# Start-up rescheduling in the ViT tower kernel: feed-forward weight loads moved to the sync queue, image shifts issued one slot earlier, and stack-row setup, weight-set build and routing-weight scaling moved to other slots

A Trainium2 kernel in raw Bass, reviewed for correctness before it was run.

## The reference

~~~python
import numpy as np
import jax
import jax.numpy as jnp
def _softmax(x, axis=-1):
    return jax.nn.softmax(x, axis=axis)
def _gelu(x):
    return jax.nn.gelu(x, approximate=True)
def _silu(x):
    return jax.nn.silu(x)
def _sigmoid(x):
    return jax.nn.sigmoid(x)
def _layernorm(x, axis=-1, eps=1e-05):
    m = jnp.mean(x, axis=axis, keepdims=True)
    v = jnp.var(x, axis=axis, keepdims=True)
    return (x - m) / jnp.sqrt(v + eps)
def _scatter_add(tgt, idx, src, axis=0):
    return tgt.at[idx].add(src)
def _segment_sum(src, seg, n):
    return jax.ops.segment_sum(src, seg, n)
kernel_name = 'mk_vit_tower_d1_tok_img512_r4_0f24f9'
def setup_inputs(seed: int=0):
    np.random.seed(seed)
    _w = jnp.asarray
    def _rec_inputs():
        import jax
        import jax.numpy as jnp
        _rk = jax.random.key(seed)
        x = -0.000121822 + 0.999869 * jax.random.normal(jax.random.fold_in(_rk, 1), (64, 3, 196, 196), jnp.float32)
        return x
    x = _rec_inputs()
    def _L0_tok_setup():
        import jax, jax.numpy as jnp
        import numpy as np
        B, C, H, N_P, HID = (64, 3, 196, 14, 128)
        P = H // N_P
        IN_DIM = C * P * P
        SEQ = N_P * N_P + 1
        def sinusoidal_position(length, d):
            pos = jnp.arange(length, dtype=jnp.float32)[:, None]
            i = jnp.arange(d)[None, :]
            angle = pos / jnp.power(10000.0, (2 * (i // 2)).astype(jnp.float32) / d)
            return jnp.where(i % 2 == 0, jnp.sin(angle), jnp.cos(angle)).astype(jnp.float32)
        key = jax.random.key(seed)
        k_img, k_w, k_b, k_tok = jax.random.split(key, 4)
        img = jax.random.normal(k_img, (B, C, H, H), dtype=jnp.float32)
        W = jax.random.normal(k_w, (HID, IN_DIM), dtype=jnp.float32) / np.sqrt(IN_DIM)
        b = jax.random.normal(k_b, (HID,), dtype=jnp.float32) * 0.01
        token = jax.random.uniform(k_tok, (1, HID), dtype=jnp.float32)
        pos = sinusoidal_position(SEQ, HID)
        return {'img': img, 'W': W, 'b': b, 'token': token, 'pos': pos}
    _L0_tok_all = _L0_tok_setup()
    _L0_tok_in = {k: v for k, v in _L0_tok_all.items() if k in ('W', 'b', 'token', 'pos')}
    del _L0_tok_all
    def _L0_attn_setup():
        import jax, jax.numpy as jnp
        import numpy as np
        from jax import lax
        DIM = 128
        BATCH = 8
        SEQ = 512
        LR = 0.1
        DECAY = 0.9
        def _reference_tuple_inner(x, Wk, bk, Wv, bv, Wq, bq, Wo, bo):
            B, S, D = x.shape
            k = x @ Wk + bk
            v = x @ Wv + bv
            q = x @ Wq + bq
            state0 = jnp.zeros((B, D, D), dtype=x.dtype)
            def step(state, kvq):
                k_t, v_t, q_t = kvq
                mem = jnp.einsum('bd,bde->be', q_t, state)
                new_state = DECAY * state + LR * jnp.einsum('bd,be->bde', k_t, v_t)
                return (new_state, mem)
            kT = jnp.swapaxes(k, 0, 1)
            vT = jnp.swapaxes(v, 0, 1)
            qT = jnp.swapaxes(q, 0, 1)
            final_state, mems = lax.scan(step, state0, (kT, vT, qT))
            outputs = jnp.swapaxes(mems, 0, 1)
            out = outputs @ Wo + bo
            return (out, final_state)
        key = jax.random.key(seed)
        ks = jax.random.split(key, 5)
        scale = DIM ** (-0.5)
        return {'x': jax.random.normal(ks[0], (BATCH, SEQ, DIM), dtype=jnp.float32), 'Wk': jax.random.normal(ks[1], (DIM, DIM), dtype=jnp.float32) * scale, 'bk': jnp.zeros((DIM,), dtype=jnp.float32), 'Wv': jax.random.normal(ks[2], (DIM, DIM), dtype=jnp.float32) * scale, 'bv': jnp.zeros((DIM,), dtype=jnp.float32), 'Wq': jax.random.normal(ks[3], (DIM, DIM), dtype=jnp.float32) * scale, 'bq': jnp.zeros((DIM,), dtype=jnp.float32), 'Wo': jax.random.normal(ks[4], (DIM, DIM), dtype=jnp.float32) * scale, 'bo': jnp.zeros((DIM,), dtype=jnp.float32)}
    _L0_attn_all = _L0_attn_setup()
    _L0_attn_in = {k: v for k, v in _L0_attn_all.items() if k in ('Wk', 'bk', 'Wv', 'bv', 'Wq', 'bq', 'Wo', 'bo')}
    del _L0_attn_all
    def _L0_ffn_setup():
        import jax, jax.numpy as jnp
        import numpy as np
        D_MODEL = 128
        N_HEADS = 8
        KV_OPTS = (8, 4, 1)
        D_K = D_MODEL // N_HEADS
        def gqa(x, wq, wk, wv, wo, n_kv):
            B, S, _ = x.shape
            groups = N_HEADS // n_kv
            q = (x @ wq).reshape(B, S, N_HEADS, D_K).transpose(0, 2, 1, 3)
            k = (x @ wk).reshape(B, S, n_kv, D_K).transpose(0, 2, 1, 3)
            v = (x @ wv).reshape(B, S, n_kv, D_K).transpose(0, 2, 1, 3)
            k = jnp.repeat(k, groups, axis=1)
            v = jnp.repeat(v, groups, axis=1)
            scores = jnp.einsum('bhqd,bhkd->bhqk', q, k) / jnp.sqrt(jnp.float32(D_K))
            attn = jax.nn.softmax(scores, axis=-1)
            out = jnp.einsum('bhqk,bhkd->bhqd', attn, v)
            out = out.transpose(0, 2, 1, 3).reshape(B, S, D_MODEL)
            return out @ wo
        key = jax.random.key(seed)
        ks = jax.random.split(key, 32)
        it = iter(ks)
        s = 0.02
        inp = {'x': jax.random.normal(next(it), (64, 256, D_MODEL), dtype=jnp.float32)}
        inp['r_w1'] = jax.random.normal(next(it), (D_MODEL, D_MODEL // 4), jnp.float32) * s
        inp['r_b1'] = jnp.zeros((D_MODEL // 4,), jnp.float32)
        inp['r_w2'] = jax.random.normal(next(it), (D_MODEL // 4, len(KV_OPTS)), jnp.float32) * s
        inp['r_b2'] = jnp.zeros((len(KV_OPTS),), jnp.float32)
        for i, nkv in enumerate(KV_OPTS):
            inp[f'wq{i}'] = jax.random.normal(next(it), (D_MODEL, D_MODEL), jnp.float32) * s
            inp[f'wk{i}'] = jax.random.normal(next(it), (D_MODEL, nkv * D_K), jnp.float32) * s
            inp[f'wv{i}'] = jax.random.normal(next(it), (D_MODEL, nkv * D_K), jnp.float32) * s
            inp[f'wo{i}'] = jax.random.normal(next(it), (D_MODEL, D_MODEL), jnp.float32) * s
        return inp
    _L0_ffn_all = _L0_ffn_setup()
    _L0_ffn_in = {k: v for k, v in _L0_ffn_all.items() if k in ('r_w1', 'r_b1', 'r_w2', 'r_b2', 'wq0', 'wk0', 'wv0', 'wo0', 'wq1', 'wk1', 'wv1', 'wo1', 'wq2', 'wk2', 'wv2', 'wo2')}
    del _L0_ffn_all
    return {'x': x, 'L0_tok_W': _L0_tok_in['W'], 'L0_tok_b': _L0_tok_in['b'], 'L0_tok_token': _L0_tok_in['token'], 'L0_tok_pos': _L0_tok_in['pos'], 'L0_attn_Wk': _L0_attn_in['Wk'], 'L0_attn_bk': _L0_attn_in['bk'], 'L0_attn_Wv': _L0_attn_in['Wv'], 'L0_attn_bv': _L0_attn_in['bv'], 'L0_attn_Wq': _L0_attn_in['Wq'], 'L0_attn_bq': _L0_attn_in['bq'], 'L0_attn_Wo': _L0_attn_in['Wo'], 'L0_attn_bo': _L0_attn_in['bo'], 'L0_ffn_r_w1': _L0_ffn_in['r_w1'], 'L0_ffn_r_b1': _L0_ffn_in['r_b1'], 'L0_ffn_r_w2': _L0_ffn_in['r_w2'], 'L0_ffn_r_b2': _L0_ffn_in['r_b2'], 'L0_ffn_wq0': _L0_ffn_in['wq0'], 'L0_ffn_wk0': _L0_ffn_in['wk0'], 'L0_ffn_wv0': _L0_ffn_in['wv0'], 'L0_ffn_wo0': _L0_ffn_in['wo0'], 'L0_ffn_wq1': _L0_ffn_in['wq1'], 'L0_ffn_wk1': _L0_ffn_in['wk1'], 'L0_ffn_wv1': _L0_ffn_in['wv1'], 'L0_ffn_wo1': _L0_ffn_in['wo1'], 'L0_ffn_wq2': _L0_ffn_in['wq2'], 'L0_ffn_wk2': _L0_ffn_in['wk2'], 'L0_ffn_wv2': _L0_ffn_in['wv2'], 'L0_ffn_wo2': _L0_ffn_in['wo2']}
def reference(x, L0_tok_W, L0_tok_b, L0_tok_token, L0_tok_pos, L0_attn_Wk, L0_attn_bk, L0_attn_Wv, L0_attn_bv, L0_attn_Wq, L0_attn_bq, L0_attn_Wo, L0_attn_bo, L0_ffn_r_w1, L0_ffn_r_b1, L0_ffn_r_w2, L0_ffn_r_b2, L0_ffn_wq0, L0_ffn_wk0, L0_ffn_wv0, L0_ffn_wo0, L0_ffn_wq1, L0_ffn_wk1, L0_ffn_wv1, L0_ffn_wo1, L0_ffn_wq2, L0_ffn_wk2, L0_ffn_wv2, L0_ffn_wo2):
    import jax
    import jax.numpy as jnp
    def _L0_tok_ref(img, W, b, token, pos):
        import jax, jax.numpy as jnp
        import numpy as np
        B, C, H, N_P, HID = (64, 3, 196, 14, 128)
        P = H // N_P
        IN_DIM = C * P * P
        SEQ = N_P * N_P + 1
        def sinusoidal_position(length, d):
            pos = jnp.arange(length, dtype=jnp.float32)[:, None]
            i = jnp.arange(d)[None, :]
            angle = pos / jnp.power(10000.0, (2 * (i // 2)).astype(jnp.float32) / d)
            return jnp.where(i % 2 == 0, jnp.sin(angle), jnp.cos(angle)).astype(jnp.float32)
        Bn = img.shape[0]
        patches = img.reshape(Bn, C, N_P, P, N_P, P)
        patches = patches.transpose(0, 2, 4, 1, 3, 5).reshape(Bn, N_P * N_P, IN_DIM)
        tokens = jnp.einsum('bsd,hd->bsh', patches, W) + b
        cls = jnp.broadcast_to(token[None, :, :], (Bn, 1, HID))
        out = jnp.concatenate([cls, tokens], axis=1) + pos
        return out
    def _L0_attn_ref(x, Wk, bk, Wv, bv, Wq, bq, Wo, bo):
        import jax, jax.numpy as jnp
        import numpy as np
        from jax import lax
        DIM = 128
        BATCH = 8
        SEQ = 512
        LR = 0.1
        DECAY = 0.9
        def _reference_tuple_inner(x, Wk, bk, Wv, bv, Wq, bq, Wo, bo):
            B, S, D = x.shape
            k = x @ Wk + bk
            v = x @ Wv + bv
            q = x @ Wq + bq
            state0 = jnp.zeros((B, D, D), dtype=x.dtype)
            def step(state, kvq):
                k_t, v_t, q_t = kvq
                mem = jnp.einsum('bd,bde->be', q_t, state)
                new_state = DECAY * state + LR * jnp.einsum('bd,be->bde', k_t, v_t)
                return (new_state, mem)
            kT = jnp.swapaxes(k, 0, 1)
            vT = jnp.swapaxes(v, 0, 1)
            qT = jnp.swapaxes(q, 0, 1)
            final_state, mems = lax.scan(step, state0, (kT, vT, qT))
            outputs = jnp.swapaxes(mems, 0, 1)
            out = outputs @ Wo + bo
            return (out, final_state)
        return _reference_tuple_inner(x, Wk, bk, Wv, bv, Wq, bq, Wo, bo)[0]
    def _L0_ffn_ref(x, r_w1, r_b1, r_w2, r_b2, wq0, wk0, wv0, wo0, wq1, wk1, wv1, wo1, wq2, wk2, wv2, wo2):
        import jax, jax.numpy as jnp
        import numpy as np
        D_MODEL = 128
        N_HEADS = 8
        KV_OPTS = (8, 4, 1)
        D_K = D_MODEL // N_HEADS
        def gqa(x, wq, wk, wv, wo, n_kv):
            B, S, _ = x.shape
            groups = N_HEADS // n_kv
            q = (x @ wq).reshape(B, S, N_HEADS, D_K).transpose(0, 2, 1, 3)
            k = (x @ wk).reshape(B, S, n_kv, D_K).transpose(0, 2, 1, 3)
            v = (x @ wv).reshape(B, S, n_kv, D_K).transpose(0, 2, 1, 3)
            k = jnp.repeat(k, groups, axis=1)
            v = jnp.repeat(v, groups, axis=1)
            scores = jnp.einsum('bhqd,bhkd->bhqk', q, k) / jnp.sqrt(jnp.float32(D_K))
            attn = jax.nn.softmax(scores, axis=-1)
            out = jnp.einsum('bhqk,bhkd->bhqd', attn, v)
            out = out.transpose(0, 2, 1, 3).reshape(B, S, D_MODEL)
            return out @ wo
        routing_input = x.mean(axis=1)
        logits = jax.nn.relu(routing_input @ r_w1 + r_b1) @ r_w2 + r_b2
        sel = jnp.argmax(jax.nn.softmax(logits, axis=-1), axis=-1)
        params = [(wq0, wk0, wv0, wo0), (wq1, wk1, wv1, wo1), (wq2, wk2, wv2, wo2)]
        out = jnp.zeros_like(x)
        for i, nkv in enumerate(KV_OPTS):
            yi = gqa(x, *params[i], nkv)
            mask = (sel == i)[:, None, None]
            out = jnp.where(mask, yi, out)
        return out
    h = _L0_tok_ref(x, L0_tok_W, L0_tok_b, L0_tok_token, L0_tok_pos)
    h = h + _L0_attn_ref(_layernorm(h, axis=-1), L0_attn_Wk, L0_attn_bk, L0_attn_Wv, L0_attn_bv, L0_attn_Wq, L0_attn_bq, L0_attn_Wo, L0_attn_bo)
    h = h + _L0_ffn_ref(_layernorm(h, axis=-1), L0_ffn_r_w1, L0_ffn_r_b1, L0_ffn_r_w2, L0_ffn_r_b2, L0_ffn_wq0, L0_ffn_wk0, L0_ffn_wv0, L0_ffn_wo0, L0_ffn_wq1, L0_ffn_wk1, L0_ffn_wv1, L0_ffn_wo1, L0_ffn_wq2, L0_ffn_wk2, L0_ffn_wv2, L0_ffn_wo2)
    return h
_drawn_inputs = setup_inputs
def setup_inputs(seed=0):
    import zlib
    import numpy as np
    out = dict(_drawn_inputs(seed))
    spreads = {'L0_attn_bk': (0.0, 0.1),
     'L0_attn_bv': (0.0, 0.1),
     'L0_attn_bq': (0.0, 0.1),
     'L0_attn_bo': (0.0, 0.295),
     'L0_ffn_r_b1': (0.0, 0.8),
     'L0_ffn_r_b2': (0.0, 0.8)}
    factors = {'L0_ffn_wq2': 8.0, 'L0_ffn_wk2': 8.0, 'L0_ffn_wv2': 8.0, 'L0_ffn_wo2': 8.0}
    for name, (base, spread) in spreads.items():
        noise = np.random.default_rng([zlib.crc32(name.encode()), seed]).standard_normal(out[name].shape)
        drawn = base * np.exp(spread * noise) if base else spread * noise
        out[name] = jnp.asarray(drawn.astype(out[name].dtype))
    for name, factor in factors.items():
        out[name] = (out[name] * factor).astype(out[name].dtype)
    return out
~~~

## The kernel before

This version passed the check below.

Parts that the change does not touch are left out, as marked.

~~~python
from contextlib import ExitStack
import concourse.bass as bass
from concourse import mybir
B, C, H, P, D = 64, 3, 196, 14, 128
N = H // P
S = N * N + 1
T = (S + 1) // 2
SP = 2 * T
IN = C * P * P
HEADS, DK = 8, 16
KV = (8, 4, 1)
ROWS = C * P
SHIFTS = 3
STEPS = (P + SHIFTS - 1) // SHIFTS
KROWS = SHIFTS * ROWS
LR, DECAY, EPS = 0.1, 0.9, 1e-05
RING = 16
PEEL = 32
BATCH = 4
SPLIT = 4
BIAS_ROW = SPLIT * DK + 2
CHUNK = 2 * SP
# ... lines 23 to 25 left out
ALU = mybir.AluOpType
ACT = mybir.ActivationFunctionType
AX = mybir.AxisListType
# ... lines 29 to 50 left out
def two(ap):
    return ap.rearrange("p (t e) -> p t e", t=2)
def column(of):
    return of.rearrange("(d a) -> d a", a=1)
def keys(kt):
    return T if kt == 0 else S - T
SHIFTED, PATCHED, TURNED, ADDED, ROUTED = 2, 3, 4, 5, 9
PROJECTED, STACKED, MAXED, TOPPED, MIXING, ENDING, STORED = 10, 11, 12, 13, 14, 15, 16
IMGS, TURNS = 4, 8
def tower(nc, ins, out):
    with ExitStack() as ctx:
        sb = lambda name, shape, dt=F32: ctx.enter_context(nc.sbuf_tensor(name, shape, dt))
        sem = lambda name: ctx.enter_context(nc.semaphore(name))
        image = ins["x"]
        ident = sb("ident", [128, 128])
        w_rows, w_perm = sb("w_rows", [128, IN]), sb("w_perm", [128, STEPS, 128])
# ... lines 67 to 78 left out
        eps, ones = sb("eps", [T, 2]), sb("ones", [T, 2])
        r_w1, r_b1 = sb("r_w1", [D, D // 4]), sb("r_b1", [D // 4, 1])
        r_w1_mean, r_w2, r_b2 = sb("r_w1_mean", [D, D // 4]), sb("r_w2", [D // 4, len(KV)]), sb("r_b2", [1, len(KV)])
        raw = [[sb(f"raw{i}{k}", [D, D if k in "qo" else n * DK]) for k in ("qk" if n == HEADS else "qkv")]
               for i, n in enumerate(KV)]
        sets = sb("sets", [D, len(KV) * 4 * D])
        img = [sb(f"img{j}", [KROWS, N * H]) for j in range(IMGS)]
        cols = [sb(f"cols{j}", [KROWS, STEPS, SP]) for j in range(2)]
# ... lines 87 to 98 left out
        sums = sb("sums", [D, TURNS])
        hidden, logits = sb("hidden", [D // 4, BATCH]), sb("logits", [1, BATCH, len(KV)])
        best, total, rtotal = (sb(x, [1, BATCH]) for x in ("best", "total", "rtotal"))
        less, e = sb("less", [1, BATCH, len(KV)]), sb("e", [1, BATCH, len(KV)])
        chance = sb("chance", [1, BATCH, len(KV)])
        best12, not0, is2, is2_1, chosen = (sb(x, [1, BATCH]) for x in ("best12", "not0", "is2", "is2_1", "chosen"))
        choice = sb("choice", [1, RING], I32)
# ... lines 106 to 108 left out
        qk = [sb(f"qk{j}", [D, 4, SP], F32R) for j in range(2)]
        stack = [sb(f"stack{j}", [BIAS_ROW + 2, HEADS, 2, SP], F32R) for j in range(4)]
        v_ones = [sb(f"v_ones{j}", [T, 2, HEADS, 2 * DK]) for j in range(2)]
        top = sb("top", [T, 2, HEADS])
        top_halves = sb("top_halves", [T, 2, 128])
        top_rows = [sb(f"top_rows{j}", [2 * HEADS, SP], F32R) for j in range(2)]
        prob = sb("prob", [T, 8, CHUNK])
        mix = sb("mix", [D, 2, SP])
# ... lines 117 to 119 left out
        ps = ctx.enter_context(nc.psum_tensor("ps", [128, 8, 512], F32))
        M0, E0, MIX, CX, CY, CZ = 0, 2, 4, 5, 6, 7
        w_rows_in, tok_in, attn_in, ffn_in = sem("w_rows_in"), sem("tok_in"), sem("attn_in"), sem("ffn_in")
        pool_step, dve_step, pe_step, dve_inner = sem("pool_step"), sem("dve_step"), sem("pe_step"), sem("dve_inner")
        w_tok_ready, add_ready, mask_ready, w_kq_ready, w_vo_ready = (
# ... lines 125 to 131 left out
        cols_ready, patches_done, h0_ready, stats1_done, mv1_done = (
            sem(x) for x in ("cols_ready", "patches_done", "h0_ready", "stats1_done", "mv1_done"))
        var1_done, rstd1_done, scaled1_done, shift1_done, norm1_done, kept = (
            sem(x) for x in ("var1_done", "rstd1_done", "scaled1_done", "shift1_done", "norm1_done", "kept"))
        turned1, x1t_ready, z_done, z_ready, scores_done, att_ready = (
            sem(x) for x in ("turned1", "x1t_ready", "z_done", "z_ready", "scores_done", "att_ready"))
# ... lines 138 to 155 left out
        IMG_DMAS, SHIFT_DMAS, STACK_DMAS = 16 * C, 16 * (SHIFTS - 1), 16 * SPLIT
        block = ctx.enter_context(nc.Block())
        def batch_of(b):
            return b.round * (RING // BATCH) + b.ring // BATCH + 1
        @block.sync
        def _(sp):
            sp.dma_start(w_rows[:, :], ins["L0_tok_W"]).then_inc(w_rows_in, 16)
            sp.wait_ge(img_padded, IMGS)
            def shift(b):
                place = img[b.ring % IMGS]
                sp.wait_ge(img_in[b.ring % IMGS], IMG_DMAS * b.use(IMGS))
                for g in range(1, SHIFTS):
                    width = N * H - g * STEPS
                    sp.dma_start(place[g::SHIFTS, 0:width],
                                 place[0::SHIFTS, g * STEPS:N * H]).then_inc(img_shifted[b.ring % IMGS], 16)
            def stack_up(b):
                sp.wait_ge(lo_ready, b.i + 1)
                if b.has(4):
                    sp.wait_ge(e_done, 8 * b.i - 24)
                if b.ring < 4 and not b.has(4):
                    sp.wait_ge(stack_set, 4)
                for s, (q_half, k_half) in enumerate(((0, 2), (0, 3), (1, 2), (1, 3))):
                    sp.dma_start(stack[b.ring % 4][s:SPLIT * DK:SPLIT, :, :, :].bitcast(F32),
                                 qk[b.ring % 2][:, q_half:k_half + 1:k_half - q_half, :].bitcast(F32)
                                 ).then_inc(stacked[b.ring % 4], 16)
            def store(b):
                sp.wait_ge(h2_ready, b.i + 1)
                for t in range(2):
                    sp.dma_start(out[bass.ds(b.i, 1), t * T:t * T + keys(t), :].rearrange("a s e -> (a s) e"),
                                 h1[b.ring][0:keys(t), t, :]).then_inc(stored[b.ring], 16)
            def bias_rows(b):
                sp.wait_ge(top_ready, b.i + 1)
                sp.dma_start(stack[b.ring % 4][BIAS_ROW:BIAS_ROW + 2, :, 0, :].bitcast(F32),
                             top_rows[b.ring % 2][:, :].bitcast(F32)).then_inc(top_in[b.ring % 4], 16)
            def load(b):
                if b.has(IMGS):
                    sp.wait_ge(cols_ready, b.i - IMGS + 1)
                for c in range(C):
                    src = image[bass.ds(b.i, 1), c, :, :].rearrange("a (i p) w -> (a p) i w", p=P)
                    r0 = SHIFTS * P * c
                    sp.dma_start(img[b.ring % IMGS][r0:r0 + SHIFTS * P:SHIFTS, 0:N * H].rearrange("p (i w) -> p i w", w=H),
                                 src).then_inc(img_in[b.ring % IMGS], 16)
            def slot(n):
                plan = [(shift, n.back(SHIFTED)), (stack_up, n.back(STACKED)), (store, n.back(STORED)),
                        (bias_rows, n.back(TOPPED)), (load, n)]
                for step, b in plan:
                    if b.exists():
                        step(b)
            run_slots(sp, slot, STORED)
            for j in range(RING):
                sp.wait_ge(stored[j], 32 * B // RING)
        @block.gpsimd
        def _(pool):
            nc.gpsimd.memset(ident[:, :], 0.0).then_inc(pool_step, 1)
            nc.gpsimd.iota(steps_i[:, 0:2], pattern=[[T, 2]], base=0, channel_multiplier=1).then_inc(pool_step, 1)
            nc.gpsimd.iota(steps_i[:, 2:3], pattern=[[0, 1]], base=-1, channel_multiplier=-1).then_inc(pool_step, 1)
            nc.gpsimd.memset(decay[:, :], DECAY).then_inc(pool_step, 1)
            nc.gpsimd.memset(causal[:, :], LR).then_inc(pool_step, 1)
            nc.gpsimd.memset(eps[:, :], EPS)
            nc.gpsimd.memset(ones[:, :], 1.0)
            nc.gpsimd.memset(half[:, :], -0.5).then_inc(half_ready, 1)
            pool.wait_ge(pool_step, 5)
            nc.gpsimd.affine_select(out=ident[:, :], in_=ident[:, :], compare_op=ALU.not_equal, fill=1.0, base=0,
                                    pattern=[[-1, 128]], channel_multiplier=1).then_inc(pool_step, 1)
            nc.gpsimd.tensor_copy(steps_f[:, :], steps_i[:, :]).then_inc(pool_step, 1)
            nc.gpsimd.affine_select(out=causal[:, :], in_=causal[:, :], compare_op=ALU.is_ge, fill=0.0,
                                    base=-1, pattern=[[1, SP]], channel_multiplier=-1).then_inc(pool_step, 1)
            pool.wait_ge(pool_step, 8)
            nc.gpsimd.tensor_tensor(powers[:, :], decay[:, :], steps_f[:, :], ALU.pow).then_inc(pool_step, 1)
            pool.wait_ge(half_ready, 1)
            def set_stack_rows():
                pool.wait_ge(kept, 1)
                for j in range(4):
                    nc.gpsimd.memset(stack[j][SPLIT * DK:, :, 0, :].bitcast(F32), 0.0)
                    nc.gpsimd.memset(stack[j][SPLIT * DK:, :, 1, :].bitcast(F32), 1.0).then_inc(stack_set, 1)
                pool.wait_ge(stack_set, 4)
            def build_sets():
                pool.wait_ge(ffn_in, 16 * 16)
                for i, n in enumerate(KV):
                    rep = HEADS // n
                    set_of = sets[:, i * 4 * D:(i + 1) * 4 * D].rearrange("p (w e) -> p w e", w=4)
                    nc.gpsimd.tensor_copy(set_of[:, 0, :].rearrange("p (d h) -> p d h", d=DK),
                                          raw[i][0][:, :].rearrange("p (h d) -> p d h", d=DK))
                    for g in range(rep):
                        last = nc.gpsimd.tensor_copy(
                            set_of[:, 1, :].rearrange("p (d r g) -> p d r g", d=DK, g=rep)[:, :, :, g],
                            raw[i][1][:, :].rearrange("p (r d) -> p d r", d=DK))
                        if n == HEADS:
                            continue
                        last = nc.gpsimd.tensor_copy(
                            set_of[:, 2, :].rearrange("p (r g d) -> p r g d", d=DK, g=rep)[:, :, g, :],
                            raw[i][2][:, :].rearrange("p (r d) -> p r d", d=DK))
                last.then_inc(sets_built, 1)
                pool.wait_ge(sets_built, 1)
            def weights_of(b):
                which = pool.value_load(choice[0:1, b.ring:b.ring + 1], min_val=0, max_val=len(KV) - 1)
                return pool.snap(which * 4 * D)
            def copy_qk(b):
# ... lines 254 to 264 left out
                nc.gpsimd.tensor_copy(w_in[b.ring % 2][:, :, :].rearrange("p w e -> p (w e)"),
                                      sets[:, bass.ds(first_column, 2 * D)]).then_inc(w_copied, 1)
            def copy_v(b):
                first_column = weights_of(b)
# ... lines 269 to 272 left out
                nc.gpsimd.tensor_copy(wv_in[b.ring % 2][:, :],
                                      sets[:, bass.ds(first_column + 2 * D, D)]).then_inc(wv_copied, 1)
                nc.gpsimd.tensor_copy(wo_in[b.ring % 4][:, :],
                                      sets[:, bass.ds(first_column + 3 * D, D)]).then_inc(wo_copied, 1)
            def spread2(b):
                pool.wait_ge(mv2_done, b.i + 1)
# ... lines 279 to 288 left out
                pool.wait_ge(var1_done, b.i + 1)
                nc.gpsimd.tensor_tensor(rstd1[:, :], var1[:, :], half[:, :], ALU.pow).then_inc(rstd1_done, 1)
                pool.wait_ge(rstd1_done, b.i + 1)
                nc.gpsimd.tensor_tensor(scaled1[:, :], mv1[:, :, 0], rstd1[:, :], ALU.mult).then_inc(scaled1_done, 1)
                pool.wait_ge(scaled1_done, b.i + 1)
                nc.gpsimd.tensor_tensor(shift1[:, :], ones[:, :], scaled1[:, :], ALU.subtract).then_inc(shift1_done, 1)
                pool.wait_ge(half_ready, 1)
                pool.wait_ge(shift1_done, b.i + 1)
                for t in range(2):
                    last = nc.gpsimd.tensor_scalar(xhat1[b.ring % 2][:, t, :], h0[:, t * D:(t + 1) * D],
                                                   rstd1[:, t:t + 1], shift1[:, t:t + 1], ALU.mult, ALU.add)
                last.then_inc(norm1_done, 1)
            def keep_h0(b):
                pool.wait_ge(attn_in, 16 * 9)
                pool.wait_ge(h0_ready, b.i + 1)
                if b.has(RING):
                    pool.wait_ge(stored[b.ring], 32 * b.round)
                nc.gpsimd.tensor_tensor(h1[b.ring][:, :, :], two(h0[:, :]), bo_rows[:, :, :], ALU.add).then_inc(kept, 1)
            def slot(n):
                plan = [(copy_qk, n.back(PROJECTED)), (copy_v, n.back(TOPPED)), (spread2, n.back(ADDED)),
                        (normalise1, n.back(PATCHED)), (keep_h0, n.back(PATCHED))]
                for step, b in plan:
                    if b.exists():
                        step(b)
                if isinstance(n.round, int) and n.i == PATCHED:
                    set_stack_rows()
                if isinstance(n.round, int) and n.i == TURNED:
                    build_sets()
            run_slots(pool, slot, TOPPED)
        @block.tensor
        def _(pe):
            pe.wait_ge(pool_step, 6)
            pe.wait_ge(dve_step, 1)
            for s in range(STEPS):
                last = nc.tensor.transpose(ps[:, s, 0:D], w_perm[:, s, :], ident[:, :])
            last.then_inc(pe_step, 1)
            pe.wait_ge(attn_in, 16 * 9)
            for k in range(3):
                last = nc.tensor.transpose(ps[:, CX, k * D:(k + 1) * D], w_raw[k][:, :], ident[:, :])
            last.then_inc(pe_step, 1)
            pe.wait_ge(dve_step, 2)
            for t in range(2):
                last = nc.tensor.matmul(ps[0:T, CY, t * T:(t + 1) * T], power_wide[:, t, :], ident[0:T, 0:T],
                                        start=True, stop=True)
            last.then_inc(pe_step, 1)
            pe.wait_ge(dve_step, 3)
            nc.tensor.matmul(ps[:, CZ, 0:D], w_bias[1][:, :], w_bias[0][:, :], start=True, stop=True)
            nc.tensor.matmul(ps[:, CZ, D:2 * D], w_bias[2][:, :], wo_attn[:, :], start=True, stop=True).then_inc(pe_step, 1)
            pe.wait_ge(pads_ready, 1)
            pe.wait_ge(w_tok_ready, 1)
            pe.wait_ge(w_vo_ready, 1)
            def patches(b, t):
                if t == 0:
                    pe.wait_ge(cols_ready, b.i + 1)
                    if b.has(1):
                        pe.wait_ge(h0_ready, b.i)
                    last_qk = b.back(PROJECTED + 1 - PATCHED)
                    if last_qk.exists():
                        pe.wait_ge(lo_ready, last_qk.i + 1)
# ... lines 348 to 360 left out
            def project_z(b):
                pe.wait_ge(x1t_ready, b.i + 1)
                topped = b.back(TOPPED - TURNED)
                if topped.exists():
                    pe.wait_ge(top_ready, topped.i + 1)
                nc.tensor.matmul(ps[:, CY, 0:SP], w_kq[:, :], x1t[:, :], start=True, stop=True).then_inc(z_done, 1)
            def scores(b):
                pe.wait_ge(z_ready, b.i + 1)
                routing = b.back(ROUTED - TURNED)
                if routing.ring % BATCH == 0 and routing.exists():
                    pe.wait_ge(hid_ready, batch_of(routing))
                nc.tensor.matmul(ps[0:T, CY, 0:SP], zt[:, 0:T], x1t[:, :], start=True, stop=True)
# ... lines 373 to 400 left out
            def route_hidden(b):
                pe.wait_ge(x2t_ready, b.i + BATCH)
                ended = b.back(ENDING - ROUTED)
                if ended.exists():
                    pe.wait_ge(mix_ready, ended.i + 1)
                if not b.has(BATCH):
                    pe.wait_ge(w1_ready, 1)
                    pe.wait_ge(ffn_in, 16 * 16)
                nc.tensor.matmul(ps[0:D // 4, MIX, 400:400 + BATCH], r_w1_mean[:, :], sums[:, b.ring % TURNS:b.ring % TURNS + BATCH],
                                 start=True, stop=True).then_inc(hid_done, 1)
            def route_logits(b):
                turned = b.back(TURNED - ROUTED)
                if not turned.exists():
                    pe.wait_ge(hid_ready, batch_of(b))
                for j in range(BATCH):
                    at = 400 + j * len(KV)
                    last = nc.tensor.matmul(ps[0:1, MIX, at:at + len(KV)], hidden[:, j:j + 1], r_w2[:, :],
                                            start=True, stop=True)
                last.then_inc(log_done, 1)
            def project_qk(b):
                pe.wait_ge(w_copied, b.i + 1)
                topped = b.back(TOPPED - PROJECTED)
                if topped.exists():
                    pe.wait_ge(v_ready, topped.i + 1)
                else:
                    pe.wait_ge(h0_ready, b.i + 1 + PROJECTED - PATCHED)
                    if b.has(1):
                        pe.wait_ge(lo_ready, b.i)
# ... lines 429 to 431 left out
            def project_v(b):
                pe.wait_ge(wv_copied, b.i + 1)
                patched = b.back(PATCHED - TOPPED)
                last_qk = b.back(PROJECTED + 1 - TOPPED)
                if patched.exists():
                    pe.wait_ge(h0_ready, patched.i + 1)
                elif last_qk.exists():
                    pe.wait_ge(lo_ready, last_qk.i + 1)
                else:
                    pe.wait_ge(v_ready, b.i)
                for t in range(2):
# ... lines 443 to 479 left out
            def mix_values(b, g):
                if g == 0:
                    routed = b.back(ROUTED - MIXING)
                    if routed.ring % BATCH == 0 and routed.exists():
                        pe.wait_ge(log_ready, batch_of(routed))
                    pe.wait_ge(v_ready, b.i + 1)
# ... lines 486 to 523 left out
            def slot(n):
                patched, turned, added = n.back(PATCHED), n.back(TURNED), n.back(ADDED)
                projected, maxed, topped = n.back(PROJECTED), n.back(MAXED), n.back(TOPPED)
                mixing, ending = n.back(MIXING), n.back(ENDING)
                routing = n.back(ROUTED) if n.back(ROUTED).ring % BATCH == 0 else Image(-1, 0)
                plan = [
                    (max_scores, maxed, 0), (key_scores, mixing, 0), (max_scores, maxed, 1), (key_scores, mixing, 1),
                    (attend_out, added), (turn_top, topped), (turn_normed1, turned), (patches, patched, 0),
# ... lines 532 to 539 left out
                ]
                for step, b, *which in plan:
                    if b.exists():
                        step(b, *which)
            run_slots(pe, slot, ENDING)
        @block.vector
        def _(dve):
# ... lines 547 to 591 left out
            nc.vector.scalar_tensor_tensor(mask[:, 0:SP], ps[0:T, CY, 0:SP], powers[:, 2:3], causal[:, :], ALU.mult, ALU.mult)
            nc.vector.scalar_tensor_tensor(mask[:, SP:SP + T], ps[0:T, CY, 0:T], powers[:, 2:3], causal[:, 0:T],
                                           ALU.mult, ALU.mult).then_inc(mask_ready, 1)
            dve.wait_ge(mask_ready, 1)
            dve.wait_ge(add_ready, 1)
            dve.wait_ge(x_pads_ready, 1)
            dve.wait_ge(halves_set, 1)
            nc.vector.memset(w_shift[:, 0:1], 0.0).then_inc(pads_ready, 1)
            def tokens(b):
                dve.wait_ge(patches_done, b.i + 1)
                if b.has(1):
                    dve.wait_ge(kept, b.i)
                    dve.wait_ge(norm1_done, b.i)
                nc.vector.tensor_tensor(two(h0[:, :]), two(ps[0:T, CX, 0:2 * D]), add_rows[:, :, :],
                                        ALU.add).then_inc(h0_ready, 1)
                dve.wait_ge(h0_ready, b.i + 1)
                for t in range(2):
                    last = nc.vector.bn_stats(stats1[:, t, :], h0[:, t * D:(t + 1) * D])
                last.then_inc(stats1_done, 1)
                dve.wait_ge(add_ready, 1)
                dve.wait_ge(stats1_done, b.i + 1)
                for t in range(2):
                    last = nc.vector.bn_aggr(mv1[:, t, :], stats1[:, t, :])
                last.then_inc(mv1_done, 1)
                if not b.has(1):
                    dve.wait_ge(ffn_in, 16 * 16)
                    nc.vector.tensor_scalar(r_w1_mean[:, :], r_w1[:, :], 1.0 / S, None, ALU.mult).then_inc(w1_ready, 1)
            def mask_scores(b):
                dve.wait_ge(scores_done, b.i + 1)
                if b.has(1):
                    dve.wait_ge(u_done, b.i)
                nc.vector.tensor_tensor(att[:, :], ps[0:T, CY, 0:SP + T], mask[:, :], ALU.mult).then_inc(att_ready, 1)
            def add_attention(b):
                dve.wait_ge(out_done, b.i + 1)
                dve.wait_ge(kept, b.i + 1)
                nc.vector.tensor_tensor(h1[b.ring][:, :, :], two(ps[0:T, CZ, 0:2 * D]), h1[b.ring][:, :, :], ALU.add).then_inc(h1_ready, 1)
                dve.wait_ge(add_ready, 1)
                dve.wait_ge(h1_ready, b.i + 1)
                for t in range(2):
                    last = nc.vector.bn_stats(stats2[:, t, :], h1[b.ring][:, t, :])
                last.then_inc(stats2_done, 1)
                dve.wait_ge(add_ready, 1)
                dve.wait_ge(stats2_done, b.i + 1)
                for t in range(2):
                    last = nc.vector.bn_aggr(mv2[:, t, :], stats2[:, t, :])
                last.then_inc(mv2_done, 1)
            def normalise2(b):
                dve.wait_ge(rstd2_done, b.i + 1)
                if b.has(1):
# ... lines 641 to 645 left out
            def route_relu(b):
                dve.wait_ge(hid_done, batch_of(b))
                if b.has(BATCH):
                    dve.wait_ge(log_done, batch_of(b) - 1)
                nc.vector.tensor_scalar(hidden[:, :], ps[0:D // 4, MIX, 400:400 + BATCH], r_b1[:, :], 0.0,
                                        ALU.add, ALU.max).then_inc(hid_ready, 1)
            def route_bias(b):
                dve.wait_ge(log_done, batch_of(b))
                if b.has(BATCH):
                    dve.wait_ge(chosen_ready, batch_of(b) - 1)
                nc.vector.tensor_tensor(logits[:, :, :], ps[0:1, MIX, 400:400 + BATCH * len(KV)].rearrange("p (j k) -> p j k", j=BATCH),
                                        r_b2[:, :].unsqueeze(1).to_broadcast([1, BATCH, len(KV)]), ALU.add).then_inc(log_ready, 1)
                dve.wait_ge(log_ready, batch_of(b))
                nc.vector.tensor_reduce(best[:, :], logits[:, :, :], AX.X, ALU.max).then_inc(best_ready, 1)
                dve.wait_ge(best_ready, batch_of(b))
                nc.vector.tensor_tensor(less[:, :, :], logits[:, :, :], best[:, :].unsqueeze(2).to_broadcast([1, BATCH, len(KV)]),
                                        ALU.subtract).then_inc(less_done, 1)
            def choose(b):
# ... lines 664 to 668 left out
                dve.wait_ge(route_step, done + 2)
                nc.vector.tensor_tensor(chance[:, :, :], e[:, :, :], rtotal[:, :].unsqueeze(2).to_broadcast([1, BATCH, len(KV)]),
                                        ALU.mult).then_inc(route_step, 1)
                dve.wait_ge(route_step, done + 3)
# ... lines 673 to 680 left out
            def maximum(b, c):
                dve.wait_ge(m_done, 8 * b.i + c + 1)
                if c == 0 and b.has(1):
                    dve.wait_ge(split_done, b.i)
                columns = ps[0:T, M0 + c % 2, 0:CHUNK].rearrange("p (h s) -> p h s", h=2)[:, :, 0:S]
# ... lines 686 to 691 left out
            def split_top(b):
                dve.wait_ge(m_read, 8 * b.i + 8)
                if b.has(1):
                    dve.wait_ge(top_turned, b.i)
                nc.vector.tensor_copy(top_halves[:, :, 0:HEADS].bitcast(F32R), top[:, :, :]).then_inc(split_hi, 1)
                dve.wait_ge(split_hi, b.i + 1)
                nc.vector.tensor_tensor(top_halves[:, :, HEADS:2 * HEADS], top[:, :, :], top_halves[:, :, 0:HEADS],
                                        ALU.subtract).then_inc(split_done, 1)
            def normalise(b):
# ... lines 701 to 712 left out
            def slot(n):
                patched, turned, added = n.back(PATCHED), n.back(TURNED), n.back(ADDED)
                projected, maxed, ending = n.back(PROJECTED), n.back(MAXED), n.back(ENDING)
                routing = n.back(ROUTED) if n.back(ROUTED).ring % BATCH == 0 else Image(-1, 0)
                choosing = n.back(ROUTED + 1) if n.back(ROUTED + 1).ring % BATCH == 0 else Image(-1, 0)
                plan = [(choose, choosing), (maximum, maxed, 0), (maximum, maxed, 1), (add_attention, added),
                        (maximum, maxed, 2), (maximum, maxed, 3), (normalise2, added), (tokens, patched),
                        (normalise, ending), (route_relu, routing), (maximum, maxed, 4), (maximum, maxed, 5),
                        (route_bias, routing), (mask_scores, turned), (maximum, maxed, 6), (maximum, maxed, 7),
                        (split_top, maxed), (finish, ending), (low_halves, projected)]
                for step, b, *which in plan:
                    if b.exists():
                        step(b, *which)
            run_slots(dve, slot, ENDING)
        @block.scalar
        def _(act):
            for to, name in ((w_raw[0], "Wq"), (w_raw[1], "Wk"), (w_raw[2], "Wv"), (wo_attn, "Wo")):
                act.dma_start(to[:, :], ins[f"L0_attn_{name}"]).then_inc(attn_in, 16)
            for to, name in zip(b_raw, ("bq", "bk", "bv")):
                act.dma_start(to[:, :], column(ins[f"L0_attn_{name}"])).then_inc(attn_in, 16)
            for t in range(2):
                act.dma_start(bo_rows[:, t, :], ins["L0_attn_bo"].partition_broadcast(T)).then_inc(attn_in, 16)
            act.dma_start(pos_rows[:, 0, :], ins["L0_tok_pos"][0:T, :]).then_inc(tok_in, 16)
            act.dma_start(pos_rows[0:S - T, 1, :], ins["L0_tok_pos"][T:S, :]).then_inc(tok_in, 16)
            act.dma_start(plus_rows[0:1, 0, :], ins["L0_tok_token"]).then_inc(tok_in, 16)
            act.dma_start(plus_rows[1:T, 0, :], ins["L0_tok_b"].partition_broadcast(T - 1)).then_inc(tok_in, 16)
            act.dma_start(plus_rows[0:S - T, 1, :], ins["L0_tok_b"].partition_broadcast(S - T)).then_inc(tok_in, 16)
            act.wait_ge(pe_step, 1)
            nc.scalar.activation(w_tok[:, :, :], ps[:, 0:STEPS, 0:D], ACT.Copy).then_inc(w_tok_ready, 1)
            act.wait_ge(pe_step, 4)
            nc.scalar.activation(w_kq[:, :], ps[:, CZ, 0:D], ACT.Copy)
            nc.scalar.activation(w_vo[:, :], ps[:, CZ, D:2 * D], ACT.Copy).then_inc(w_vo_ready, 1)
            for to, name in ((r_w1, "r_w1"), (r_w2, "r_w2")):
                act.dma_start(to[:, :], ins[f"L0_ffn_{name}"]).then_inc(ffn_in, 16)
            act.dma_start(r_b1[:, :], column(ins["L0_ffn_r_b1"])).then_inc(ffn_in, 16)
            act.dma_start(r_b2[:, :], ins["L0_ffn_r_b2"].rearrange("(a k) -> a k", a=1)).then_inc(ffn_in, 16)
            for i in range(len(KV)):
                set_of = sets[:, i * 4 * D:(i + 1) * 4 * D].rearrange("p (w e) -> p w e", w=4)
                act.dma_start(raw[i][0][:, :], ins[f"L0_ffn_wq{i}"]).then_inc(ffn_in, 16)
                act.dma_start(raw[i][1][:, :], ins[f"L0_ffn_wk{i}"]).then_inc(ffn_in, 16)
                v_to = set_of[:, 2, :] if KV[i] == HEADS else raw[i][2][:, :]
                act.dma_start(v_to, ins[f"L0_ffn_wv{i}"]).then_inc(ffn_in, 16)
                act.dma_start(set_of[:, 3, :], ins[f"L0_ffn_wo{i}"]).then_inc(ffn_in, 16)
            act.wait_ge(x_pads_ready, 1)
            act.wait_ge(cols_padded, 2)
            act.wait_ge(ones_set, 1)
            def patch_columns(b, part):
                if part == 0:
                    act.wait_ge(img_in[b.ring % IMGS], IMG_DMAS * b.use(IMGS))
                    act.wait_ge(img_shifted[b.ring % IMGS], SHIFT_DMAS * b.use(IMGS))
                    if b.has(2):
                        act.wait_ge(patches_done, b.i - 1)
                first, end = ((0, 3), (3, STEPS))[part]
                last = nc.scalar.activation(cols[b.ring % 2][:, first:end, 1:S],
                                            img[b.ring % IMGS][:, :].rearrange("p (t w) -> p w t", w=P)[:, first:end, :],
                                            ACT.Copy)
                if part == 1:
                    last.then_inc(cols_ready, 1)
            def keep_x1t(b):
                act.wait_ge(turned1, b.i + 1)
                if b.has(1):
                    act.wait_ge(scores_done, b.i)
                nc.scalar.activation(x1t[:, 0:S], ps[:, CY, 0:S], ACT.Copy).then_inc(x1t_ready, 1)
            def keep_z(b):
                act.wait_ge(z_done, b.i + 1)
                if b.has(1):
                    act.wait_ge(scores_done, b.i)
# ... lines 780 to 799 left out
            def exponent(b, c):
                act.wait_ge(e_done, 8 * b.i + c + 1)
                if b.has(1):
                    act.wait_ge(pv_done, 2 * b.i - (1 if c < 4 else 0))
                nc.scalar.activation(prob[:, c, :], ps[0:T, E0 + c % 2, 0:CHUNK], ACT.Exp,
                                     scale=DK ** -0.5).then_inc(exp_done, 1)
            def top_row(b):
                act.wait_ge(top_turned, b.i + 1)
                if b.has(2):
                    act.wait_ge(top_in[(b.ring - 2) % 4], 16 * b.back(2).use(4))
                nc.scalar.activation(top_rows[b.ring % 2][:, :], ps[0:2 * HEADS, CY, SP:2 * SP], ACT.Copy).then_inc(top_ready, 1)
            def keep_v(b):
                act.wait_ge(v_done, b.i + 1)
# ... lines 813 to 828 left out
            def slot(n):
                shifted, turned, added = n.back(SHIFTED), n.back(TURNED), n.back(ADDED)
                projected, topped, mixing, ending = n.back(PROJECTED), n.back(TOPPED), n.back(MIXING), n.back(ENDING)
                routing = n.back(ROUTED) if n.back(ROUTED).ring % BATCH == 0 else Image(-1, 0)
                plan = [(exponent, mixing, 0), (exponent, mixing, 1), (keep_x1t, turned), (top_row, topped),
                        (keep_mix, ending),
                        (exponent, mixing, 2), (exponent, mixing, 3), (keep_z, turned), (patch_columns, shifted, 0),
# ... lines 836 to 838 left out
                        (keep_u, turned), (patch_columns, shifted, 1)]
                for step, b, *which in plan:
                    if b.exists():
                        step(b, *which)
            run_slots(act, slot, ENDING)
def build(nc, ins, out):
    tower(nc, ins, out)
INPUTS = ["x", "L0_tok_W", "L0_tok_b", "L0_tok_token", "L0_tok_pos",
          "L0_attn_Wk", "L0_attn_bk", "L0_attn_Wv", "L0_attn_bv", "L0_attn_Wq", "L0_attn_bq", "L0_attn_Wo", "L0_attn_bo",
          "L0_ffn_r_w1", "L0_ffn_r_b1", "L0_ffn_r_w2", "L0_ffn_r_b2",
          "L0_ffn_wq0", "L0_ffn_wk0", "L0_ffn_wv0", "L0_ffn_wo0",
          "L0_ffn_wq1", "L0_ffn_wk1", "L0_ffn_wv1", "L0_ffn_wo1",
          "L0_ffn_wq2", "L0_ffn_wk2", "L0_ffn_wv2", "L0_ffn_wo2"]
def kernel(**inputs):
# ... lines 853 to 855 left out
    nc = bacc.Bacc("TRN2", target_bir_lowering=False, num_devices=1)
    arrays, ins = {}, {}
    for name in INPUTS:
        a = np.ascontiguousarray(inputs[name])
        arrays[f"in_{name}"] = a
        ins[name] = nc.dram_tensor(f"in_{name}", a.shape, mybir.dt.from_np(a.dtype), kind="ExternalInput").ap()
    out = nc.dram_tensor("out", (B, S, D), F32, kind="ExternalOutput").ap()
    build(nc, ins, out)
    return run_bass_kernel_spmd(nc, [arrays], core_ids=[0]).results[0]["out"]
~~~

## The change

The change shortens the start of the pipeline. The sixteen feed-forward weight loads leave the scalar engine's prologue and are spread over sync-engine slots 3 to 6, behind the first image loads. The shift copies of an image are issued one slot after its load. GpSimd fills the constant stack rows before its slots begin, and the work that needs the feed-forward weights (`build_sets`, `r_w1_mean`) moves to slot 7, just ahead of its first use in routing and projection.

~~~diff
--- before.py
+++ after.py
@@ -194,14 +194,30 @@
                     src = image[bass.ds(b.i, 1), c, :, :].rearrange("a (i p) w -> (a p) i w", p=P)
                     r0 = SHIFTS * P * c
                     sp.dma_start(img[b.ring % IMGS][r0:r0 + SHIFTS * P:SHIFTS, 0:N * H].rearrange("p (i w) -> p i w", w=H),
                                  src).then_inc(img_in[b.ring % IMGS], 16)
+            def ffn_weights(i):
+                set_of = sets[:, i * 4 * D:(i + 1) * 4 * D].rearrange("p (w e) -> p w e", w=4)
+                sp.dma_start(raw[i][0][:, :], ins[f"L0_ffn_wq{i}"]).then_inc(ffn_in, 16)
+                sp.dma_start(raw[i][1][:, :], ins[f"L0_ffn_wk{i}"]).then_inc(ffn_in, 16)
+                v_to = set_of[:, 2, :] if KV[i] == HEADS else raw[i][2][:, :]
+                sp.dma_start(v_to, ins[f"L0_ffn_wv{i}"]).then_inc(ffn_in, 16)
+                sp.dma_start(set_of[:, 3, :], ins[f"L0_ffn_wo{i}"]).then_inc(ffn_in, 16)
+            def routing_weights():
+                for to, name in ((r_w1, "r_w1"), (r_w2, "r_w2")):
+                    sp.dma_start(to[:, :], ins[f"L0_ffn_{name}"]).then_inc(ffn_in, 16)
+                sp.dma_start(r_b1[:, :], column(ins["L0_ffn_r_b1"])).then_inc(ffn_in, 16)
+                sp.dma_start(r_b2[:, :], ins["L0_ffn_r_b2"].rearrange("(a k) -> a k", a=1)).then_inc(ffn_in, 16)
             def slot(n):
-                plan = [(shift, n.back(SHIFTED)), (stack_up, n.back(STACKED)), (store, n.back(STORED)),
-                        (bias_rows, n.back(TOPPED)), (load, n)]
+                plan = [(stack_up, n.back(STACKED)), (store, n.back(STORED)), (bias_rows, n.back(TOPPED)),
+                        (shift, n.back(1)), (load, n)]
                 for step, b in plan:
                     if b.exists():
                         step(b)
+                if isinstance(n.round, int) and 3 <= n.i < 3 + len(KV):
+                    ffn_weights(n.i - 3)
+                if isinstance(n.round, int) and n.i == 3 + len(KV):
+                    routing_weights()
             run_slots(sp, slot, STORED)
             for j in range(RING):
                 sp.wait_ge(stored[j], 32 * B // RING)
         @block.gpsimd
@@ -223,9 +239,8 @@
             pool.wait_ge(pool_step, 8)
             nc.gpsimd.tensor_tensor(powers[:, :], decay[:, :], steps_f[:, :], ALU.pow).then_inc(pool_step, 1)
             pool.wait_ge(half_ready, 1)
             def set_stack_rows():
-                pool.wait_ge(kept, 1)
                 for j in range(4):
                     nc.gpsimd.memset(stack[j][SPLIT * DK:, :, 0, :].bitcast(F32), 0.0)
                     nc.gpsimd.memset(stack[j][SPLIT * DK:, :, 1, :].bitcast(F32), 1.0).then_inc(stack_set, 1)
                 pool.wait_ge(stack_set, 4)
@@ -309,12 +324,11 @@
                         (normalise1, n.back(PATCHED)), (keep_h0, n.back(PATCHED))]
                 for step, b in plan:
                     if b.exists():
                         step(b)
-                if isinstance(n.round, int) and n.i == PATCHED:
-                    set_stack_rows()
-                if isinstance(n.round, int) and n.i == TURNED:
+                if isinstance(n.round, int) and n.i == ROUTED - 2:
                     build_sets()
+            set_stack_rows()
             run_slots(pool, slot, TOPPED)
         @block.tensor
         def _(pe):
             pe.wait_ge(pool_step, 6)
@@ -612,9 +626,9 @@
                 dve.wait_ge(stats1_done, b.i + 1)
                 for t in range(2):
                     last = nc.vector.bn_aggr(mv1[:, t, :], stats1[:, t, :])
                 last.then_inc(mv1_done, 1)
-                if not b.has(1):
+                if isinstance(b.round, int) and b.i == 4:
                     dve.wait_ge(ffn_in, 16 * 16)
                     nc.vector.tensor_scalar(r_w1_mean[:, :], r_w1[:, :], 1.0 / S, None, ALU.mult).then_inc(w1_ready, 1)
             def mask_scores(b):
                 dve.wait_ge(scores_done, b.i + 1)
@@ -741,19 +755,8 @@
             nc.scalar.activation(w_tok[:, :, :], ps[:, 0:STEPS, 0:D], ACT.Copy).then_inc(w_tok_ready, 1)
             act.wait_ge(pe_step, 4)
             nc.scalar.activation(w_kq[:, :], ps[:, CZ, 0:D], ACT.Copy)
             nc.scalar.activation(w_vo[:, :], ps[:, CZ, D:2 * D], ACT.Copy).then_inc(w_vo_ready, 1)
-            for to, name in ((r_w1, "r_w1"), (r_w2, "r_w2")):
-                act.dma_start(to[:, :], ins[f"L0_ffn_{name}"]).then_inc(ffn_in, 16)
-            act.dma_start(r_b1[:, :], column(ins["L0_ffn_r_b1"])).then_inc(ffn_in, 16)
-            act.dma_start(r_b2[:, :], ins["L0_ffn_r_b2"].rearrange("(a k) -> a k", a=1)).then_inc(ffn_in, 16)
-            for i in range(len(KV)):
-                set_of = sets[:, i * 4 * D:(i + 1) * 4 * D].rearrange("p (w e) -> p w e", w=4)
-                act.dma_start(raw[i][0][:, :], ins[f"L0_ffn_wq{i}"]).then_inc(ffn_in, 16)
-                act.dma_start(raw[i][1][:, :], ins[f"L0_ffn_wk{i}"]).then_inc(ffn_in, 16)
-                v_to = set_of[:, 2, :] if KV[i] == HEADS else raw[i][2][:, :]
-                act.dma_start(v_to, ins[f"L0_ffn_wv{i}"]).then_inc(ffn_in, 16)
-                act.dma_start(set_of[:, 3, :], ins[f"L0_ffn_wo{i}"]).then_inc(ffn_in, 16)
             act.wait_ge(x_pads_ready, 1)
             act.wait_ge(cols_padded, 2)
             act.wait_ge(ones_set, 1)
             def patch_columns(b, part):
~~~

## The check

The check is the build for the chip, then a run in the instruction-level simulator with its race detector on. The run must end, and the outputs must be finite and agree with the reference within bounds. The ways it can end:

A. it passes
B. a data race: two accesses to the same memory (SBUF, PSUM or DRAM) that nothing orders, a PSUM bank conflict among them
C. a semaphore race: a wait that different increments can meet, or an increment or clear that is not ordered with a wait and can change what the wait sees
D. deadlock or hang: instructions wait on each other for ever, whether the build finds the cycle, the simulator stops, or the run times out
E. NaN or inf turns up in an output or on the way
F. wrong values: finite, but they differ from the reference by more than the check allows
G. a read of memory that was never written or still holds another tile's data, or an access out of bounds
H. the build refuses the kernel: no space, an operand or instruction that the hardware rules do not allow, or a check of the builder such as low-precision accumulation
I. the chip stops the program with an error

## The review, before the run

**`ffn_in` counts.** `ffn_weights` runs for `3 <= n.i < 3 + len(KV)`, which is slots 3, 4 and 5 with four DMAs each. `routing_weights` runs at slot 6 with four more. That makes 16 DMAs of 16, or 256, equal to every `wait_ge(ffn_in, 16 * 16)`. The wait needs all of the increments, so no subset can meet it. The `isinstance(n.round, int)` guards restrict the code to unrolled slots, and `PEEL = 32` should cover slots 3 to 7.

**Deadlock around the late weights.** This place deserves the least trust.
- DVE blocks in `tokens(4)`, slot 7, and GpSimd blocks in `build_sets`, slot 7. Both need sync to finish slot 6.
- Sync slot 6 has no `stack_up`, `store` or `bias_rows` yet. It waits for `img_in` of image 5, then for `load(6)`, which needs `cols_ready >= 3`.
- That is `patch_columns(2)` in ACT slot 4. It stands behind `keep_x1t(0)`, `keep_z(0)` and `keep_u(0)`, which need PE, DVE and GpSimd work of slot 4 or earlier. None of that needs `ffn_in`.
- GpSimd reaches `build_sets` after `spread2(2)`, `normalise1(4)` and `keep_h0(4)`. DVE signals `h0_ready` and `mv1_done` for image 4 before its own `ffn_in` wait. `add_attention(2)` and `normalise2(2)` precede `tokens` in the DVE plan. There is no cycle.

**Consumers of the routing weights.**
- `route_hidden(0)` runs at slot 9 and waits `w1_ready` and `ffn_in`. The scaling is in DVE slot 7, and the increment is on the `tensor_scalar` itself.
- `b.i == 4` holds once, so `w1_ready` reaches 1 exactly once.
- `r_w2` is read by PE after that same `ffn_in` wait.
- `r_b1` and `r_b2` are read by DVE in `route_relu` and `route_bias` from slot 9, behind DVE's slot-7 wait.

**`raw` and `sets`.** DMAs write `raw`, plane 3 of each set and plane 2 of set 0. GpSimd writes the other planes after `ffn_in`, with no overlap. The first `copy_qk` is in GpSimd slot 10, after `sets_built` in slot 7.

**Image buffers.**
- `shift(b)` moves from the start of sync slot b+2 to slot b+1, before `load(b+1)`. It still waits `img_in` at `IMG_DMAS * b.use(IMGS)`, and that load was issued one slot earlier.
- Overwriting the shifted rows is safe. `load(b)` already waited `cols_ready >= b.i - 3`, so ACT had finished with image b-4, whose own `img_shifted` wait covers the old shift DMAs.
- `load(b+4)` uses the same chain, so the source rows of an in-flight shift are not overwritten.
- Each use still adds 48 to `img_in` and 32 to `img_shifted`, and uses of one buffer do not overlap.
- Moving `stack_up`, `store` and `bias_rows` ahead adds no cycle. `shift(n-1)` now follows `bias_rows(n-12)`, but in image order it is still issued earlier than before. ACT needs it only in slot n+1.

**Stack rows.** The removed `pool.wait_ge(kept, 1)` waited on GpSimd's own `keep_h0(0)`. The visible memsets touch neither `h0` nor `h1`. `stack` is its own tensor, and its rows 64 to 67 are disjoint from the rows 0 to 63 that `stack_up` writes. Sync waits `stack_set >= 4` in the first four `stack_up` calls, before `bias_rows` overwrites rows 66 and 67. Leaving `kept` in place before the slots would have hung, so removing it is necessary.

**Hardware rules.** These are the same plain, uncast HBM-to-SBUF copies, now issued from SP. The Trainium skill's "DMA: Bandwidth & Descriptors" page treats SP and ACT alike as hardware-descriptor issuers. The weight tiles are far below its descriptor limit.

**Numerics and layout.** No arithmetic, operand shape or PSUM address changes. `r_w1_mean` has the same value, computed later. No new uninitialised read appears.

The remaining doubt is in the omitted lines: an ordering there that leaned on the old DVE `ffn_in` wait at image 0, or on the `kept` wait.

A 92%, B 2%, C 1%, D 3%, E 0.5%, F 0.5%, G 0.5%, H 0.5%, I 0%

Forecast: A

## The result

The version failed with a data race.

~~~text
RaceCondition: Serialization hazard (Pool instruction with Q7 core 4 writing SBUF partitions 64-79 then Pool instruction with Q7 core 0 writing SBUF partitions 64-79): the earlier instruction is Pool instruction #17 and engine Pool is only synchronized with Pool instructions through #16 when the current instruction issues; two Q7 cores both reading, or both writing, the same 16 SBUF partitions at the same time can corrupt data and hang the Pool engine (seen on trn2 hardware). Make the Pool engine wait for the earlier instruction's completion before it issues the current one.
Earlier instruction:
I-1452 :  PL TensorTensor wait:S[pool_step]>=8 out=[dt.float32@powers_set:[[3, 99], [1, 3]]] in=[dt.float32@decay_set:[[3, 99], [1, 3]], dt.float32@steps_f_set:[[3, 99], [1, 3]]] op=AluOpType.pow  update:S[pool_step]++1
Current instruction:
I-1454 :  PL Memset wait:S[half_ready]>=1 out=[dt.float32@stack0_set+202752:[[3168, 4], [396, 8], [1, 198]]] mode=Const constant=0 
~~~

## The repair

A later version passed the same check. Against the failing version:

~~~diff
--- before.py
+++ after.py
@@ -234,18 +234,19 @@
             nc.gpsimd.affine_select(out=ident[:, :], in_=ident[:, :], compare_op=ALU.not_equal, fill=1.0, base=0,
                                     pattern=[[-1, 128]], channel_multiplier=1).then_inc(pool_step, 1)
             nc.gpsimd.tensor_copy(steps_f[:, :], steps_i[:, :]).then_inc(pool_step, 1)
             nc.gpsimd.affine_select(out=causal[:, :], in_=causal[:, :], compare_op=ALU.is_ge, fill=0.0,
                                     base=-1, pattern=[[1, SP]], channel_multiplier=-1).then_inc(pool_step, 1)
             pool.wait_ge(pool_step, 8)
             nc.gpsimd.tensor_tensor(powers[:, :], decay[:, :], steps_f[:, :], ALU.pow).then_inc(pool_step, 1)
             pool.wait_ge(half_ready, 1)
             def set_stack_rows():
+                pool.wait_ge(pool_step, 9)
                 for j in range(4):
                     nc.gpsimd.memset(stack[j][SPLIT * DK:, :, 0, :].bitcast(F32), 0.0)
                     nc.gpsimd.memset(stack[j][SPLIT * DK:, :, 1, :].bitcast(F32), 1.0).then_inc(stack_set, 1)
                 pool.wait_ge(stack_set, 4)
             def build_sets():
                 pool.wait_ge(ffn_in, 16 * 16)
                 for i, n in enumerate(KV):
                     rep = HEADS // n
                     set_of = sets[:, i * 4 * D:(i + 1) * 4 * D].rearrange("p (w e) -> p w e", w=4)
~~~

## Why

**The two instructions.** Both run on GpSimd, and the tool names them.

- The earlier one is `nc.gpsimd.tensor_tensor(powers[:, :], decay[:, :], steps_f[:, :], ALU.pow)`. Its output pattern `[[3, 99], [1, 3]]` starts at partition 0 and covers 99 partitions. Partitions 64-79 are core 4's share.
- The current one is the first memset of `set_stack_rows`, on `stack[0][SPLIT * DK:, :, 0, :]`. `SPLIT * DK` is 4 × 16 = 64. The printed offset 202752 is 64 × 3168, and 3168 is one row (8 × 2 × 198). It writes four partitions, 64 to 67.

The tool gives that memset to Q7 core 0, although its partitions are 64-67. This fits cores being counted from an instruction's start partition, which is an inference from the message. Two different cores then write within partitions 64-79. The bytes belong to different tensors; the hazard is on the group of 16 partitions.

**Why nothing orders them.** The Trainium skill's "GPSIMD Engine Reference" says that consecutive Pool instructions are no barrier between the cores: each core goes on when its own share is done. Apart from what an instruction's own implementation does, a wait on completion or an explicit drain is what orders them.

Count `pool_step`: five increments from the two memsets, two iotas and one more memset at the start, then the two `affine_select` and one `tensor_copy` make eight. `powers` adds the ninth. The last Pool wait on it is `pool.wait_ge(pool_step, 8)`, which stands before `powers`. That matches "only synchronized with Pool instructions through #16", with `powers` as #17.

The one wait left between the two is `pool.wait_ge(half_ready, 1)`. Its increment comes from the memset of `half`, earlier than `powers`, so it says nothing about `powers`.

**What the change did.** Before it, `set_stack_rows` ran at slot `PATCHED`, after `keep_h0(0)`, and began with `pool.wait_ge(kept, 1)`. `keep_h0` follows `powers` on Pool, so its completion also covered `powers`; Pool's own `rstd1_done` wait in `normalise1(0)`, one step earlier, had covered it already. The `kept` wait touched no buffer of the memsets, yet it separated the cores. The change deleted it and moved the call to just before `run_slots(pool, slot, TOPPED)`, directly behind `powers`. The deletion itself was forced, since `kept` is incremented only inside the slots; the missing part was a replacement.

**The repair.** It adds one line, `pool.wait_ge(pool_step, 9)`. Nine needs every increment in the shown lines, the one on `powers` included, so all cores have finished it before the first memset issues. This cures the hazard; it does not merely silence the check. The eight memsets cover the same partitions, 64 to 67, with the same core assignment, and need no wait among themselves. The existing `pool.wait_ge(stack_set, 4)` separates them from the slots.

The repair touches nothing else and passes. So the moved weight loads, the earlier shifts, the later `build_sets` and the later `r_w1_mean` had no part in the failure.

**Not settled.** The shown Pool code has 12 instructions up to `powers`, and why the tool calls it #17 is not shown.

## On a chip

Yes, it could: the tool message says that two cores writing the same 16 partitions at once can corrupt data and hang the Pool engine, and that this was seen on trn2 hardware. The Trainium skill's "GPSIMD Engine Reference" supports the missing order between cores, though it speaks of stale reads and not of two writers. This kernel was not run on a chip, so whether the short `powers` instruction would really overlap the memset is open.

## The review in hindsight

The review missed it, with B at 2%. The step that failed is in "Stack rows": "The visible memsets touch neither `h0` nor `h1`. `stack` is its own tensor, and its rows 64 to 67 are disjoint from the rows 0 to 63 that `stack_up` writes." Those sentences are true; the fault was to take them as enough. The review had just noted that the deleted wait was on GpSimd's own increment. It then assumed that a same-engine wait matters only if the two instructions share bytes, and compared tensors against `stack_up` without looking at the Pool instruction now directly ahead.

The printed code showed the warning signs. The call now follows `powers`, whose `pool_step` increment is the ninth, while Pool waits only for 8. `powers` starts at partition 0 and the memset at partition 64. The GPSIMD page says program order does not hold the cores together.

That page states only the stale-read form, and its fixed core-to-partition mapping would put both writes on core 4, so the exact rule came with the tool message. Still, removing Pool's own completion wait without a substitute was a place to stop.

The closing doubt did name the `kept` wait but looked for the dependence in omitted lines; it was in the shown ones. The remark that keeping that wait before the slots would hang was right, as was closing the `ffn_in` paths.

## What to carry to other kernels

Before deleting or moving a GpSimd wait on GpSimd's own semaphore, or moving Pool work ahead of one, list which earlier Pool instructions its completion covered, and check that another wait still covers them. Compare Pool neighbours by partition group and start partition as well as by tensor: one starting at 0 and one starting at 64 can put different Q7 cores on the same 16 partitions. Count the semaphore to the increment of the last Pool instruction ahead; a wait for 8 where that instruction makes the ninth does not cover it.
